# A change to a kernel

A Trainium2 kernel in raw Bass. Each change is traced through the code before it is run; then its result is given, and at the end why.

## The inputs

From the reference program:

~~~python
kernel_name = 'mk_prb_d2_jaxref_r8_5c1fb0'
~~~

The reference program's inputs, by name, type and shape:

~~~text
L0_attn_x: float32 [16, 256, 128]
L0_attn_q_w: float32 [128, 128]
L0_attn_q_b: float32 [128]
L0_attn_k_w: float32 [128, 128]
L0_attn_k_b: float32 [128]
L0_attn_v_w: float32 [128, 128]
L0_attn_v_b: float32 [128]
L0_attn_out_w: float32 [128, 128]
L0_attn_out_b: float32 [128]
L0_attn_proj: float32 [32, 8]
L0_attn_gamma: float32 [128]
L0_attn_beta: float32 [128]
L0_ffn_wqkv: float32 [2, 128, 1536]
L0_ffn_q_scale: float32 [2, 64]
L0_ffn_k_scale: float32 [2, 64]
L0_ffn_wo: float32 [2, 512, 128]
L0_ffn_ln_g: float32 [2, 128]
L0_ffn_ln_b: float32 [2, 128]
L0_ffn_w1: float32 [2, 128, 682]
L0_ffn_b1: float32 [2, 682]
L0_ffn_w2: float32 [2, 341, 128]
L0_ffn_b2: float32 [2, 128]
L1_attn_Wk: float32 [128, 128]
L1_attn_bk: float32 [128]
L1_attn_Wq: float32 [128, 128]
L1_attn_bq: float32 [128]
L1_attn_Wv: float32 [128, 128]
L1_attn_bv: float32 [128]
L1_attn_Wo: float32 [128, 128]
L1_attn_bo: float32 [128]
L1_ffn_Wr: float32 [128, 8]
L1_ffn_rb: float32 [8]
L1_ffn_W1: float32 [8, 128, 256]
L1_ffn_W2: float32 [8, 256, 128]
L1_ffn_W3: float32 [8, 128, 256]
L1_ffn_Ws1: float32 [128, 256]
L1_ffn_Ws2: float32 [256, 128]
L1_ffn_Ws3: float32 [128, 256]
~~~

## The kernel

This version passes the check below. Parts that the changes do not touch are left out, as marked.

~~~python
from contextlib import ExitStack
import numpy as np
import concourse.bass as bass
from concourse import mybir
ALU = mybir.AluOpType
ACT = mybir.ActivationFunctionType
AX = mybir.AxisListType
F32 = mybir.dt.float32
BF16 = mybir.dt.bfloat16
I32 = mybir.dt.int32
P = 128
BATCHES, SEQ, D = 16, 256, 128
G = 2
T = G * SEQ
TT = T // P
TURNS = BATCHES // G
FH, FD, FM = 16, 8, 32
LH, LD, WIN, DEPTH = 8, 64, 64, 2
INNER = LH * LD
HID = int(D * 4 * 2 / 3)
HC = [(0, 128), (128, 128), (256, HID - 256)]
AH, AD = 16, 8
# ... lines 23 to 27 left out
COUNTS = {
    "xnT_ps": 1, "favor_qk_ps": 2, "favor_map_ps": 8, "favor_v_ps": 1, "favor_score_ps": 32,
    "favor_pv": 8, "favor_den": 2, "favor_out_ps": 1,
    "loc_raw_ps": 16, "loc_ss_ps": 4, "loc_sum_ps": 2, "loc_rT_ps": 2, "loc_rb_ps": 8, "loc_v_ps": 8,
    "loc_max_ps": 16, "loc_nmT_ps": 4, "loc_sT_ps": 32, "loc_den": 8, "loc_pv": 8, "loc_wo_ps": 4,
# ... lines 33 to 37 left out
    "x_kept": 1, "xnT": 1, "hT": 4, "favor_qk": 2, "favor_sq": 2, "favor_phi": 8, "favor_sums": 2, "att_sums": 2,
    "loc_sq": 16, "loc_ss": 2, "loc_rT": 2, "loc_v": 8, "loc_nmT": 4, "loc_p": 32,
    "glu_h": 8, "glu_sq": 2, "glu_gain": 1, "glu_gate": 6,
    "xn2T": 1, "att_qk": 2, "att_part1": 1, "att_part2": 1, "att_nmT": 1, "att_p": 32, "route_exp": 1, "moe_silu": 18,
    "route_T": 1, "moe_w": 8,
    "xn": 1, "favor_v": 1, "favor_p": 32, "favor_att": 2, "favor_res": 1,
# ... lines 44 to 46 left out
    "x1": 1, "xn2": 1, "att_v": 1, "att_rec": 2, "att_mx": 32, "att_nm": 1, "att_o": 2, "route_l": 1, "route_w": 1,
    "moe_h": 18, "result": 1,
    "vec_step": 1, "route_d": 1, "moe_base": 1,
    "loc_rot": 16, "favor_done": 1, "att_rest": 1, "att_part3": 1, "moe_xw": 8,
    "stack_in": 26 * 16, "nm_out": 16, "nm_in": 32,
}
def consts():
# ... lines 54 to 58 left out
    c["block8"] = ((p[:, None] % 32) // FD == p[None, :] // FM).astype(f)
# ... lines 60 to 104 left out
def build(nc, w, x, out):
    with ExitStack() as ctx:
        def sb(name, shape, dt=F32):
            return ctx.enter_context(nc.sbuf_tensor(name, shape, dt))
        bank = [ctx.enter_context(nc.psum_tensor(f"bank{i}", [P, 512], F32)) for i in range(8)]
        sem = {n: ctx.enter_context(nc.semaphore(n)) for n in COUNTS}
# ... lines 111 to 117 left out
        W = {}
# ... lines 119 to 125 left out
        fbias = sb("fbias", [P, 2])
# ... lines 127 to 137 left out
        st = sb("st", [P, TT, 6])
        mv = sb("mv", [P, TT, 2])
        st_in = sb("st_in", [P, TT, 6])
        mv_in = sb("mv_in", [P, TT, 2])
        rs_in = sb("rs_in", [P, TT])
        xn = sb("xn", [P, TT, D])
        xnT = sb("xnT", [P, T])
        hT = sb("hT", [P, G, SEQ + 1])
        rs = sb("rs", [P, 64])
# ... lines 147 to 152 stand in the diff
        heads = sb("heads", [P, G, 2 * SEQ])
        res = sb("res", [P, TT, D])
        lsq = sb("lsq", [P, 2, T])
        lc = sb("lc", [P, 8, T])
        ls = sb("ls", [P, 2, T])
# ... lines 158 to 164 stand in the diff
        loT = mh
        xB = sb("xB", [P, T])
        cen = sb("cen", [P, T])
        csq = lsq[:, 0, :]
        gate = ls
        glu_gates = [ls[:, 0, :], ls[:, 1, :], lsq[:, 1, :]]
        hid = fqs[:, 0:3, :]
        xn2T = sb("xn2T", [P, T])
        lsb = [ls[:, 0, :], ls[:, 1, :], cen[:], xn2T[:]]
        lrec = ls[:, :, 0:SEQ]
        aqk, arest = fqs[:, 0:2, :], fqs[:, 2:4, :]
# ... lines 176 to 188 left out
        xw = [cen[:], xB[:]]
        avz = sb("avz", [P, TT, AH, 32])
        amx = sb("amx", [P, TT, AH])
        anm = sb("anm", [P, TT, 2, AH], BF16)
        anmT = sb("anmT", [2 * AH, T], BF16)
        apr = [x[:, 4 + i, :] for x in (phi, lc) for i in range(4)]
        route = sb("route", [P, 10, TT * EX])
        rsm = sb("rsm", [P, 8, TT])
        silu = sb("silu", [P, 2, T])
# ... lines 198 to 206 stand in the diff
                  6: ((9,), (10,), (11,)), 7: ((12,), (13,), (14, 15))}
        RINGS = {"short": range(0, 6), "long": range(6, 8), "quad": range(0, 4), "norm": range(4, 8), "rows": [4, 7, 5, 6], "wide": [4, 5, 6, 0], "wide1": [4, 5, 7, 0],
                 "five": range(0, 5), "seven": [0, 1, 2, 3, 4, 7, 5], "acc": [6], "tail": [7, 5], "spare": [7]}
# ... lines 210 to 216 stand in the diff
        def job(name, k, freed_by, count, ahead=0):
            ring = ("quad", "wide", "quad", "wide1")[k // 4] if name == "loc_max" else "long" if (name, k) in LONG else RING_OF[name] if name in RING_OF else "short"
            i = RINGS[ring][turns_of[ring] % len(RINGS[ring])]
            turns_of[ring] += 1
            AT[name, k] = (i, last_in[i] if i in last_in else None, ahead)
            last_in[i] = (freed_by, count, ahead, last_in[i] if i in last_in else None)
        def favor_jobs(*slot):
            if slot in FAVOR_AT:
                quad = FAVOR_AT[slot]
                if quad % 4 == 0:
                    job("favor_pv", quad // 4, "favor_att", quad // 4 + 1)
                for n in range(4 * quad, 4 * quad + 4):
                    job("favor_score", n, "favor_p", n + 1)
        def gate_jobs(q):
            for n in (2 * q, 2 * q + 1):
                job("moe_g", n, "moe_silu", n + 1)
        def unit_jobs(q):
            for n in (2 * q, 2 * q + 1):
                job("moe_u", n, "moe_h", n + 1)
        for l in range(DEPTH):
            job("loc_ss", l, "loc_ss", l + 1)
            for c in range(8):
                job("loc_raw", 8 * l + c, "loc_sq", 8 * l + c + 1)
# ... lines 240 to 246 stand in the diff
            favor_jobs(l, "sums")
            job("loc_rT", l, "loc_rT", l + 1)
            favor_jobs(l, "rT")
            for p in range(4):
                job("loc_rb", 4 * l + p, "loc_qk", 8 * l + 2 * p + 2)
                favor_jobs(l, "rb", p)
            for g in range(2):
                for i in range(4):
                    job("loc_max", 8 * l + 4 * g + i, "loc_mx", 8 * l + 4 * g + (i if g == 0 else (i + 1) % 4) + 1)
            job("loc_nmT", 2 * l, "loc_nmT", 2 * l + 1)
            for n in range(5):
                k = 4 * l + n
                if n == 2:
                    job("loc_nmT", 2 * l + 1, "loc_nmT", 2 * l + 2)
# ... lines 261 to 263 left out
                if l == 1 and n == 3:
                    job("favor_out", 0, "favor_res", 1)
                if n >= 1:
                    job("loc_den", k - 1, "loc_rec", k)
                    job("loc_pv", k - 1, "loc_o", k)
            for b in range(G):
                job("loc_wo", 2 * l + b, "loc_x", 2 * l + b + 1)
            if l == 0:
                favor_jobs(l, "mean")
                job("glu_mean", l, "glu_cen", l + 1)
                job("glu_var", l, "glu_var", l + 1)
                favor_jobs(l, "var")
                job("glu_rb", l, "glu_hn", l + 1)
                favor_jobs(l, "gain")
# ... lines 278 to 280 left out
            else:
                job("glu_cen", 0, "glu_sq", 2)
                for c in range(3):
                    job("glu_g", 3 + c, "glu_gs", c + 1)
                    job("glu_a", 3 + c, "glu_as", c + 1)
                    if c == 0:
                        job("glu_var", 1, "glu_var", 2)
                    if c == 1:
# ... lines 289 to 296 stand in the diff
            job("att_qk", i, "att_qk", i + 1)
        job("att_v", 0, "att_v", 1)
        def weight_job(q):
            job("moe_w", q, "moe_w", q)
        def max_jobs(q, part):
            for pair in MAX_AT[q][part] if q in MAX_AT else ():
                for i in (2 * pair, 2 * pair + 1):
                    job("att_max", i, "att_mx", i + 1)
# ... lines 305 to 311 left out
        weight_job(2)
        unit_jobs(1)
        for q in range(2, EX):
            if q > 2:
                gate_jobs(q)
            max_jobs(q, 0)
            weight_job(q + 1)
            unit_jobs(q)
# ... lines 320 to 327 stand in the diff
                job("att_sT", b * AH + h, "att_p", b * AH + h + 1)
        job("favor_v", 0, "favor_v", 1, ahead=1)
        def bank_of(name, k=0):
            return bank[AT[name, k][0]]
        def counters(eng, it):
            def now(name, count):
                return COUNTS[name] * (it + 1) + count
            def prior(name, count=None):
                return COUNTS[name] * it + (COUNTS[name] if count is None else count)
            def freed(name, k=0):
                i, before, ahead = AT[name, k]
                by, count, turn, held = before if before else last_in[i]
                if turn and before and it + 1 == TURNS and not ahead:
                    by, count, turn, held = held
                turn += it - ahead - (0 if before else 1)
                return sem[by], max(COUNTS[by] * (turn + 1) + count, 1)
            return now, prior, freed
        @block.sync
        def _(sp):
            for n in COUNTS:
                sp.sem_inc(sem[n], COUNTS[n])
# ... lines 349 to 353 left out
            for it in range(TURNS):
                now, prior, freed = counters(sp, it)
                if it + 1 < TURNS:
# ... lines 357 to 364 left out
                for level, ready in enumerate(("att_part1", "att_part2", "att_part3")):
# ... lines 366 to 371 left out
                sp.wait_ge(sem["att_nmT"], now("att_nmT", 1))
# ... lines 373 to 381 left out
            sp.wait_ge(stored, 16 * (TURNS + 1))
        N_LOADS = len(W)
        @block.gpsimd
        def _(pool):
            pool.wait_ge(loaded, 16 * N_LOADS)
            nc.gpsimd.memset(hT[:], 0.0).then_inc(started, 1)
# ... lines 388 to 390 left out
            for i in range(4):
                o = 16 * (i % 2) + FD
                nc.gpsimd.memset(avz[:, :, 4 * i:4 * i + 4, o:o + FD], 1.0).then_inc(started, 1)
# ... lines 394 to 396 left out
            for it in range(TURNS):
                now, prior, freed = counters(pool, it)
# ... lines 399 to 409 left out
                pool.wait_ge(sem["result"], prior("result"))
                nc.gpsimd.tensor_tensor(x1[:], x_in[:], W["rows"][:, 3, :].unsqueeze(1).broadcast_to([P, TT, D]),
# ... lines 412 to 414 left out
                nc.gpsimd.tensor_tensor(parts[:, :, 2, :], arest, parts[:, :, 1, :],
                                        ALU.subtract).then_inc(sem["att_part3"], 1)
# ... lines 417 to 422 left out
        def _(pe):
# ... lines 424 to 432 left out
            for i, weights in enumerate((W["fw"], W["aw"])):
# ... lines 434 to 443 left out
            pe.wait_ge(started, 9)
            I = W["ident"]
            def transpose4(o, src, name):
                for j in range(TT):
                    last = nc.tensor.transpose(o[:, j * P:(j + 1) * P], src[:, j, :], I[:])
                last.then_inc(sem[name], 1)
            def turn_input(it):
                now, prior, freed = counters(pe, it)
# ... lines 452 to 464 stand in the diff
                o = bank_of("favor_v")
                for j in range(TT):
                    last = mm(o[:, j * P:(j + 1) * P], xnT[:, j * P:(j + 1) * P], W["fw"][:, 2, :],
                              start=True, stop=True)
                last.then_inc(sem["favor_v_ps"], 1)
            def att_project(it, b):
                now, prior, freed = counters(pe, it)
                pe.wait_ge(sem["att_o"], now("att_o", b + 1))
                for j in (2 * b, 2 * b + 1):
                    for side in range(2):
                        q0 = side * SEQ + j % 2 * P
                        last = mm(bank_of("final")[:, j * P:(j + 1) * P], heads[:, b, q0:q0 + P],
                                  W["aw"][:, 3 + side, :], start=False, stop=(side == 1), skip_group_check=True)
# ... lines 478 to 484 stand in the diff
                def favor_map(w_):
                    pe.wait_ge(sem["favor_sq"], now("favor_sq", w_ + 1))
                    for c in range(4):
                        pe.wait_ge(*freed("favor_map", 4 * w_ + c))
                    for c in range(4):
                        r = slice(32 * c, 32 * c + 32)
                        mm(bank_of("favor_map", 4 * w_ + c)[:], projblk[r, :], fqk[r, w_, :], start=True, stop=False)
                    for c in range(4):
                        r = slice(32 * c, 32 * c + 32)
                        mm(bank_of("favor_map", 4 * w_ + c)[:], sqblk[r, :], fsq[r, w_, :],
                           start=False, stop=True).then_inc(sem["favor_map_ps"], 1)
                def favor_score(quad):
                    b, c = divmod(quad, 4)
# ... lines 498 to 510 left out
                def favor_pv(quad):
                    b, c = divmod(quad, 4)
                    if c == 0:
                        pe.wait_ge(*freed("favor_pv", b))
                        pe.wait_ge(sem["favor_v"], now("favor_v", 1))
# ... lines 516 to 528 left out
                def favor_heads(*slot):
                    if slot in FAVOR_AT:
                        favor_score(FAVOR_AT[slot])
                    if slot in FAVOR_PV:
                        favor_pv(FAVOR_PV[slot])
                def favor_project():
                    pe.wait_ge(*freed("favor_out"))
                    o = bank_of("favor_out")
                    pe.wait_ge(sem["favor_att"], now("favor_att", 2))
                    for j in range(TT):
                        b, t = divmod(j, 2)
                        for side in range(2):
                            q0 = side * SEQ + t * P
                            last = mm(o[:, j * P:(j + 1) * P], heads[:, b, q0:q0 + P], W["fw"][:, 3 + side, :],
                                      start=(side == 0), stop=(side == 1))
                    last.then_inc(sem["favor_out_ps"], 1)
                for l in range(DEPTH):
                    h = hT[:, :, 0:SEQ]
# ... lines 547 to 552 stand in the diff
                        pe.wait_ge(sem["loc_sq"], now("loc_sq", 8 * l + 4 * g + 4))
                        for qk in range(2):
                            for ab in range(2):
                                r0 = 64 * qk + 32 * ab
                                last = mm(bank_of("loc_ss", l)[r0:r0 + 32, :], W["sumrow"][:, g, :], sq4[2 * qk + ab],
                                          start=(g == 0), stop=(g == 1), skip_group_check=True)
                        last.then_inc(sem["loc_ss_ps"], 1)
                    for p, (qk, g) in enumerate(PAIRS):
                        for ab in range(2):
                            n, c = 8 * l + 2 * p + ab, 4 * qk + 2 * g + ab
                            pe.wait_ge(*freed("loc_raw", n))
                            mm(bank_of("loc_raw", n)[:], W["wqkv"][:, l, c * P:(c + 1) * P], h,
                               start=True, stop=True).then_inc(sem["loc_raw_ps"], 1)
                        if l == 0 and p % 2 == 0:
                            favor_map(p // 2)
                        if it and l == 0 and p == 0:
                            att_project(it - 1, 1)
                        if p == 2:
                            sums(0)
                    def values(j):
                        pe.wait_ge(*freed("loc_v", TT * l + j))
# ... lines 574 to 581 stand in the diff
                    pe.wait_ge(sem["loc_ss"], now("loc_ss", l + 1))
                    for j in range(TT):
                        last = mm(bank_of("loc_sum", l)[:, j * 16:j * 16 + 16], lsq[:, 0, j * P:(j + 1) * P],
                                  W["sumcol"][:], start=True, stop=True)
                    last.then_inc(sem["loc_sum_ps"], 1)
                    values(3)
                    favor_heads(l, "sums")
                    pe.wait_ge(*freed("loc_rT", l))
                    o = bank_of("loc_rT", l).bitcast(BF16)
# ... lines 591 to 596 left out
                    favor_heads(l, "rT")
                    pe.wait_ge(sem["loc_rT"], now("loc_rT", l + 1))
                    for p in range(4):
# ... lines 600 to 602 left out
                        favor_heads(l, "rb", p)
                    for g in range(2):
# ... lines 605 to 610 left out
                        for bt in range(TT):
                            b, t = divmod(bt, 2)
# ... lines 613 to 624 left out
                        if g == 0:
                            favor_heads(l, "nmT")
                    def maxima_rows(g):
                        pe.wait_ge(*freed("loc_nmT", 2 * l + g))
                        o = bank_of("loc_nmT", 2 * l + g).bitcast(BF16)
# ... lines 630 to 636 left out
                    def loc_sT(k):
                        g, b = divmod(k % 4, 2)
# ... lines 639 to 652 left out
                        if k % 2 == 0:
                            pe.wait_ge(sem["loc_nmT"], now("loc_nmT", 2 * l + g + 1))
# ... lines 655 to 661 left out
                    def loc_pv(k):
                        g, b = divmod(k % 4, 2)
# ... lines 664 to 672 left out
                        pe.wait_ge(*freed("loc_pv", k))
                        pe.wait_ge(sem["loc_v"], now("loc_v", TT * (l + 1)))
                        for ab in range(2):
                            for kt, (c0, q0, nq) in enumerate(spans):
                                for i in range(4):
                                    d0 = (4 * g + i) * LD + ab * HALF
                                    last = mm(bank_of("loc_pv", k)[32 * i:32 * i + 32, ab * SEQ + q0:ab * SEQ + q0 + nq],
                                              lv[:, 2 * b + kt, d0:d0 + HALF], lp[4 * (k % 2) + i][:, c0:c0 + nq],
                                              start=(ab == 0 and kt == 0), stop=(kt == 1), skip_group_check=True)
                        last.then_inc(sem["loc_pv"], 1)
                    for n in range(5):
# ... lines 684 to 692 left out
                        if n >= 1:
                            loc_pv(k - 1)
# ... lines 695 to 702 left out
                    if l == 0:
                        favor_heads(l, "mean")
# ... lines 705 to 714 left out
                        favor_heads(l, "var")
# ... lines 716 to 722 left out
                        favor_heads(l, "gain")
# ... lines 724 to 731 left out
                    else:
                        pe.wait_ge(*freed("glu_cen"))
                        for b in range(G):
                            pe.wait_ge(sem["glu_h"], now("glu_h", 6 + 2 * b))
                            last = mm(bank_of("glu_cen")[:, b * SEQ:(b + 1) * SEQ], W["center"][:], hT[:, b, 0:SEQ],
# ... lines 737 to 773 left out
                            mm(o[:, j * P:(j + 1) * P], I[:], x1[:, j, :], start=False, stop=False, skip_group_check=True)
                        for c, (r0, m) in enumerate(HC):
                            pe.wait_ge(sem["glu_hid"], now("glu_hid", 4 + c))
                            for j in range(TT):
                                last = mm(o[:, j * P:(j + 1) * P], hid[0:m, c, j * P:(j + 1) * P],
                                          W["w2"][0:m, 1, c, :], start=False, stop=(c == 2), skip_group_check=True)
                    last.then_inc(sem["glu_out_ps"], 1)
                    if l == 0:
# ... lines 782 to 788 stand in the diff
                transpose4(o, ftm, "xn2T_ps")
                pe.wait_ge(sem["xn2T"], now("xn2T", 1))
                pe.wait_ge(*freed("route"))
                o = bank_of("route")
                for j in range(TT):
                    last = mm(o[:, j * EX:(j + 1) * EX], xn2T[:, j * P:(j + 1) * P], W["wr"][:],
                              start=True, stop=True)
                last.then_inc(sem["route_ps"], 1)
# ... lines 797 to 800 left out
                pe.wait_ge(*freed("att_v"))
                o = bank_of("att_v")
# ... lines 803 to 835 left out
                def att_max(pair):
                    b, hh = divmod(pair, AH // 2)
# ... lines 838 to 867 left out
                expert_unit(1)
                for q in range(2, EX):
                    if q > 2:
                        expert_gate(q)
                    att_maxes(q, 0)
                    expert_weight(q + 1)
                    expert_unit(q)
                    att_maxes(q, 1)
# ... lines 876 to 881 stand in the diff
                for j in range(TT):
                    last = nc.tensor.transpose(o[0:2 * AH, j * P:(j + 1) * P],
                                               anm[:, j, :, :].rearrange("p a h -> p (a h)"), W["ident4"][:, 0:P])
# ... lines 885 to 890 stand in the diff
                    b, hh = divmod(pair, AH // 2)
                    t = b * SEQ
                    for odd in range(2):
                        pe.wait_ge(*freed("att_sT", 2 * pair + odd))
                    for kt in range(2):
                        for odd in range(2):
                            o = bank_of("att_sT", 2 * pair + odd)
                            r = slice(64 * odd, 64 * odd + STACK + 2)
# ... lines 899 to 902 left out
                def att_pv(quad):
                    b, i = divmod(quad, 4)
                    if i == 0:
                        pe.wait_ge(*freed("att_pv", b))
                        pe.wait_ge(sem["att_v"], now("att_v", 1))
# ... lines 908 to 920 left out
                for pair in range(G * AH // 2 + 2):
                    if pair < G * AH // 2:
                        att_sT(pair)
# ... lines 924 to 929 left out
                if it + 1 < TURNS:
# ... lines 931 to 934 left out
        def _(act):
            A = nc.scalar.activation
            act.wait_ge(prep, 14)
            act.wait_ge(started, 9)
            def shifted(src, name, k):
                A(hT[0:64, :, 0:SEQ], src[0:64, :].rearrange("p (b t) -> p b t", b=G), ACT.Copy).then_inc(sem[name], 1)
                A(hT[64:P, :, 1:SEQ + 1], src[64:P, :].rearrange("p (b t) -> p b t", b=G), ACT.Copy).then_inc(sem[name], 1)
            def turn_input(it):
                now, prior, freed = counters(act, it)
# ... lines 944 to 966 stand in the diff
                    for c in range(8):
                        n = 8 * l + c
                        act.wait_ge(sem["loc_c"], now("loc_c", n + 1))
                        if c >= 4:
                            act.wait_ge(sem["loc_ss_ps"], now("loc_ss_ps", 2 * l + 1))
                        A(sq4[c % 4], bank_of("loc_raw", n)[:], ACT.Square).then_inc(sem["loc_sq"], 1)
                        if l == 0 and c % 4 == 1:
                            if c == 1:
                                act.wait_ge(sem["att_pv"], prior("att_pv"))
                            for i in range(c - 1, c + 3):
                                act.wait_ge(sem["favor_map_ps"], now("favor_map_ps", i + 1))
                                A(phi[:, i, :], bank_of("favor_map", i)[:], ACT.Exp, bias=phibias[:, 0:1]).then_inc(
# ... lines 979 to 985 stand in the diff
                            act.wait_ge(sem["loc_pv"], now("loc_pv", 4))
                        A(lv[:, j, :], bank_of("loc_v", n)[:], ACT.Copy).then_inc(sem["loc_v"], 1)
                    if l == 0:
                        act.wait_ge(sem["favor_v_ps"], now("favor_v_ps", 1))
                        act.wait_ge(sem["att_pv"], prior("att_pv"))
                        spread_values("favor_v")
                    act.wait_ge(sem["loc_rT_ps"], now("loc_rT_ps", l + 1))
                    A(lrT[:], bank_of("loc_rT", l)[0:48, 0:256].bitcast(BF16), ACT.Copy).then_inc(sem["loc_rT"], 1)
                    act.wait_ge(sem["favor_pv"], now("favor_pv", 4 * l + 4))
                    if l == 0:
                        act.wait_ge(sem["final_ps"], prior("final_ps"))
                    A(heads[:, l, :], bank_of("favor_pv", l)[:], ACT.Copy).then_inc(sem["favor_sums"], 1)
                    for k in range(16 * l, 16 * l + 16):
                        if k % 8 == 0:
                            g = k // 8 % 2
                            act.wait_ge(sem["loc_nmT_ps"], now("loc_nmT_ps", 2 * l + g + 1))
                            A(lnmT[:, g, :], bank_of("loc_nmT", 2 * l + g)[:, 0:256].bitcast(BF16), ACT.Copy).then_inc(
                                sem["loc_nmT"], 1)
                        act.wait_ge(sem["loc_sT_ps"], now("loc_sT_ps", k + 1))
                        if k >= 8:
                            act.wait_ge(sem["loc_pv"], now("loc_pv", k // 4 - 1))
                        A(lp[k % 8], bank_of("loc_sT", k)[:, 0:LSPAN], ACT.Exp).then_inc(sem["loc_p"], 1)
                    for b in range(G):
                        t = slice(b * SEQ, (b + 1) * SEQ)
                        act.wait_ge(sem["loc_x"], now("loc_x", 2 * l + b + 1))
                        A(hT[0:64, b, 0:SEQ], xB[0:64, t], ACT.Copy).then_inc(sem["glu_h"], 1)
                        A(hT[64:P, b, 1:SEQ + 1], xB[64:P, t], ACT.Copy).then_inc(sem["glu_h"], 1)
                    if l == 0:
                        act.wait_ge(sem["glu_cen"], now("glu_cen", l + 1))
                        A(csq, cen[:], ACT.Square).then_inc(sem["glu_sq"], 1)
                        for c, (r0, m) in enumerate(HC):
# ... lines 1017 to 1020 left out
                            A(gate[0:m, n % 2, :], bank_of("glu_g", n)[0:m, :], ACT.Gelu,
                                    bias=b1s[0:m, 6 * l + 2 * c + 1:6 * l + 2 * c + 2]).then_inc(sem["glu_gate"], 1)
                    else:
                        act.wait_ge(sem["glu_cen_ps"], now("glu_cen_ps", 1))
                        A(csq, bank_of("glu_cen")[:], ACT.Square).then_inc(sem["glu_sq"], 1)
                        act.wait_ge(sem["glu_rb_ps"], now("glu_rb_ps", 2))
                        A(cen[:], bank_of("glu_rb", 1)[:], ACT.Copy).then_inc(sem["glu_gain"], 1)
                        for c, (r0, m) in enumerate(HC):
                            act.wait_ge(sem["glu_gs"], now("glu_gs", c + 1))
                            A(glu_gates[c][0:m, :], glu_gates[c][0:m, :], ACT.Gelu,
                              bias=b1s[0:m, 7 + 2 * c:8 + 2 * c]).then_inc(sem["glu_gate"], 1)
                    if l:
                        A(warm[:], W["ident"][:, 0:1], ACT.Exp)
                    if l == 0:
                        act.wait_ge(sem["glu_x"], now("glu_x", 1))
# ... lines 1036 to 1043 stand in the diff
                    act.wait_ge(sem["att_qk_ps"], now("att_qk_ps", i + 1))
                    A(aqk[:, i, :], bank_of("att_qk", i)[:], ACT.Identity, bias=apb[:, i:i + 1],
                      scale=(AD ** -0.5, 1.0)[i]).then_inc(sem["att_qk"], 1)
                act.wait_ge(sem["route_d"], now("route_d", 1))
                A(rsm[:, 4:6, :], rsm[:, 2:4, :], ACT.Exp).then_inc(sem["route_exp"], 1)
                act.wait_ge(sem["att_qk"], now("att_qk", 2))
                act.wait_ge(sem["stack_in"], prior("stack_in"))
                A(parts[:, :, 0, :], aqk, ACT.Copy).then_inc(sem["att_part1"], 1)
                act.wait_ge(sem["att_rest"], now("att_rest", 1))
                A(parts[:, :, 1, :], arest, ACT.Copy).then_inc(sem["att_part2"], 1)
                act.wait_ge(sem["att_v_ps"], now("att_v_ps", 1))
                act.wait_ge(sem["favor_pv"], now("favor_pv", 8))
                spread_values("att_v")
                def gates(q):
                    for n in (2 * q, 2 * q + 1):
# ... lines 1059 to 1061 left out
                        A(silu[:, n % 2, :], bank_of("moe_g", n)[:], ACT.Silu).then_inc(sem["moe_silu"], 1)
                def widen(q):
                    act.wait_ge(sem["moe_w_ps"], now("moe_w_ps", q))
                    if q >= 3:
                        act.wait_ge(sem["moe_xw"], now("moe_xw", q - 2))
                    A(wide_w[q % 2], bank_of("moe_w", q)[:], ACT.Copy).then_inc(sem["moe_w"], 1)
                gates(0)
                act.wait_ge(sem["route_T_ps"], now("route_T_ps", 1))
                A(wT, bank_of("route_T")[0:3 * EX, 0:256].bitcast(BF16), ACT.Copy).then_inc(sem["route_T"], 1)
# ... lines 1071 to 1084 stand in the diff
                        act.wait_ge(sem["att_pv"], now("att_pv", k // 4 - 1))
                    A(apr[k % 8], bank_of("att_sT", k)[:], ACT.Exp).then_inc(sem["att_p"], 1)
                    if k == 21:
                        act.wait_ge(sem["att_pv"], now("att_pv", 4))
                        act.wait_ge(sem["favor_out_ps"], now("favor_out_ps", 1))
                        A(heads[:, 0, :], bank_of("att_pv", 0)[:], ACT.Copy).then_inc(sem["att_sums"], 1)
                act.wait_ge(sem["att_pv"], now("att_pv", 8))
                A(heads[:, 1, :], bank_of("att_pv", 1)[:], ACT.Copy).then_inc(sem["att_sums"], 1)
        @block.vector
        def _(dve):
# ... lines 1095 to 1102 left out
            made(V.tensor_scalar(fbias[:], W["cols"][:, 0:2], FD ** -0.5, None, ALU.mult))
# ... lines 1104 to 1121 left out
            V.tensor_tensor(W["rows"][:, 3, :], W["rows"][:, 3, :], W["rows"][:, 6, :], ALU.add)
            for i, r in enumerate((1, 5)):
                V.tensor_tensor(W["rows"][:, r, :], bank[3][:, i * D:(i + 1) * D], W["rows"][:, r, :], ALU.add)
# ... lines 1125 to 1130 left out
            def link(ins):
                step[0] += 1
                ins.then_inc(sem["vec_step"], 1)
                dve.wait_ge(sem["vec_step"], COUNTS["vec_step"] + step[0])
# ... lines 1135 to 1152 left out
            def scale(src, dst, at):
# ... lines 1154 to 1157 left out
            def norm(src, dst, eps):
# ... lines 1159 to 1161 left out
                return scale(src, dst, 0)
            def by_row(i):
                return W["rows"][:, i, :].unsqueeze(1).broadcast_to([P, TT, D])
# ... lines 1165 to 1176 left out
            def input_scale(it):
                now, prior, freed = counters(dve, it)
# ... lines 1179 to 1182 left out
            def turn_output(it):
                now, prior, freed = counters(dve, it)
# ... lines 1185 to 1193 left out
            for it in range(TURNS):
                now, prior, freed = counters(dve, it)
                def favor_out(b):
# ... lines 1197 to 1200 left out
                def favor_heads(*slot):
                    if slot in FAVOR_AT:
                        quad = FAVOR_AT[slot]
                        if quad >= 2:
                            dve.wait_ge(sem["favor_pv"], now("favor_pv", quad - 1))
                        for n in range(4 * quad, 4 * quad + 4):
                            dve.wait_ge(sem["favor_score_ps"], now("favor_score_ps", n + 1))
                            V.tensor_tensor(fpt[n % 8], bank_of("favor_score", n)[:, 0:384], W["causal"][:],
                                            ALU.mult).then_inc(sem["favor_p"], 1)
                for l in range(DEPTH):
                    for p, (qk, g) in enumerate(PAIRS):
# ... lines 1212 to 1217 left out
                        if p == 0:
                            if l:
                                dve.wait_ge(sem["loc_sT_ps"], now("loc_sT_ps", 16))
                            else:
                                dve.wait_ge(sem["att_pv"], prior("att_pv"))
                        V.tensor_tensor(v3(lc[:, c, :]), raw[0], tab(0), ALU.mult)
                        if m >= 2:
                            dve.wait_ge(sem["loc_rot"], now("loc_rot", 2 * m - 2))
                        V.tensor_tensor(part[1], raw[0], tab(3), ALU.mult).then_inc(sem["loc_c"], 1)
                        dve.wait_ge(sem["loc_raw_ps"], now("loc_raw_ps", 2 * m + 2))
                        V.tensor_tensor(part[0], raw[1], tab(1), ALU.mult)
                        V.tensor_tensor(v3(lc[:, c + 1, :]), raw[1], tab(2), ALU.mult).then_inc(sem["loc_c"], 1)
# ... lines 1230 to 1235 stand in the diff
                    link(rsqrt(64))
                    r3, rest = rs[:, 0:64].rearrange("p (j h) -> p j h", j=TT), ra[:, 0:64].rearrange(
                        "p (j h) -> p j h", j=TT)
                    link(V.tensor_copy(lr3[:, :, 0, :], r3))
                    link(V.tensor_tensor(rest, r3, lr3[:, :, 0, :], ALU.subtract))
                    link(V.tensor_copy(lr3[:, :, 1, :], rest))
                    V.tensor_tensor(lr3[:, :, 2, :], rest, lr3[:, :, 1, :], ALU.subtract).then_inc(sem["loc_rs"], 1)
                    favor_heads(l, "sums")
                    favor_heads(l, "rT")
                    for p, (qk, g) in enumerate(PAIRS):
# ... lines 1246 to 1250 left out
                        favor_heads(l, "rb", p)
# ... lines 1252 to 1262 left out
                    favor_out(l)
                    for n in range(4):
                        k = 4 * l + n
                        g, b = divmod(n, 2)
# ... lines 1267 to 1269 left out
                        dve.wait_ge(sem["loc_pv"], now("loc_pv", k + 1))
                        V.tensor_tensor(loT[:, 2 * g:2 * g + 2, b * SEQ:(b + 1) * SEQ],
                                        bank_of("loc_pv", k)[:].rearrange("p (a t) -> p a t", a=2),
                                        lrec[:, k % 2, :].unsqueeze(1).broadcast_to([P, 2, SEQ]),
                                        ALU.mult).then_inc(sem["loc_o"], 1)
                        if k == 5:
                            dve.wait_ge(sem["favor_out_ps"], now("favor_out_ps", 1))
                            dve.wait_ge(stored, it * 16 + 16)
                            V.tensor_tensor(res[:], bank_of("favor_out")[:].rearrange("p (t d) -> p t d", t=TT), xn[:],
# ... lines 1279 to 1281 left out
                            if it + 1 < TURNS:
                                input_scale(it + 1)
                    for b in range(G):
                        n, t = 2 * l + b, slice(b * SEQ, (b + 1) * SEQ)
                        dve.wait_ge(sem["loc_wo_ps"], now("loc_wo_ps", n + 1))
                        V.tensor_tensor(xB[:, t], bank_of("loc_wo", n)[:, 0:SEQ], (xB if l else xnT)[:, t],
                                        ALU.add).then_inc(sem["loc_x"], 1)
                    if l == 0:
                        dve.wait_ge(sem["glu_mean_ps"], now("glu_mean_ps", l + 1))
                        dve.wait_ge(sem["glu_h"], now("glu_h", 4))
                        V.tensor_tensor(cen[:].rearrange("p (b t) -> p b t", b=G), hT[:, :, 0:SEQ],
                                              bank_of("glu_mean", l)[:].rearrange("p (b t) -> p b t", b=G),
                                              ALU.subtract).then_inc(sem["glu_cen"], 1)
                    favor_heads(l, "mean")
                    if l:
                        moments(res)
                        link(V.tensor_scalar(ra[:, TT:2 * TT], mv[:, :, 1], 1e-6, None, ALU.add))
                        for j in range(TT):
                            ins = V.scalar_tensor_tensor(res[:, j, :], res[:, j, :], mv[:, j, 0:1], W["rows"][:, 2, :],
                                                         ALU.subtract, ALU.mult)
                        link(ins)
                    elif it + 1 < TURNS:
# ... lines 1304 to 1307 left out
                    rsqrt(2 * TT if l or it + 1 < TURNS else TT).then_inc(sem["glu_rs"], 1)
                    if l == 0 and it + 1 < TURNS:
                        dve.wait_ge(sem["glu_rs"], now("glu_rs", 1))
                        input_root()
                    favor_heads(l, "var")
# ... lines 1313 to 1319 left out
                    if l == 0:
                        dve.wait_ge(sem["glu_rb_ps"], now("glu_rb_ps", l + 1))
                        V.tensor_tensor(cen[:], cen[:], bank_of("glu_rb", l)[:], ALU.mult).then_inc(sem["glu_hn"], 1)
                        favor_heads(l, "gain")
# ... lines 1324 to 1361 left out
                norm(bank_of("glu_out", 1)[:].rearrange("p (t d) -> p t d", t=TT), ftm, 1e-5).then_inc(sem["xn2"], 1)
# ... lines 1363 to 1370 left out
                link(V.tensor_tensor(choice, logits, W["rb"][:].unsqueeze(1).broadcast_to([P, TT, EX]), ALU.add))
# ... lines 1372 to 1412 left out
                def att_reduces(q, part):
                    for pair in MAX_AT[q][part] if q in MAX_AT else ():
                        for n in (2 * pair, 2 * pair + 1):
                            b, h = divmod(n, AH)
# ... lines 1417 to 1438 left out
                if it + 1 == TURNS:
                    turn_output(it)
_WEIGHTS = None
def kernel(**inputs):
# ... lines 1443 to 1453 left out
    a["fw"] = np.stack([g("L0_attn_" + n) for n in ("q_w", "k_w", "v_w", "out_w")], 1)
    def sides(m):
        n = m.shape[1]
        o = np.zeros((2, 4, 2, 16, n), np.float32)
        o[:, :, :, 0:FD] = m.reshape(2, 2, 4, FD, n).transpose(0, 2, 1, 3, 4)
        return o.reshape(2, P, n).transpose(1, 0, 2)
    a["fw"] = np.concatenate([a["fw"][:, 0:3], sides(a["fw"][:, 3])], 1)
    a["projT"] = np.tile(g("L0_attn_proj").T, (P // FD, 1))
# ... lines 1462 to 1474 left out
    a["rows"] = spread(np.stack([g("L0_attn_v_b"), g("L0_attn_out_b"), g("L0_attn_gamma"), g("L0_attn_beta"),
                                 g("L1_attn_bv"), g("L1_attn_bo"), g("L0_ffn_b2")[1]]))
    wqkv = g("L0_ffn_wqkv").transpose(1, 0, 2)
    halves = wqkv[:, :, 0:2 * INNER].reshape(D, DEPTH, 2, 2, 4, 2, HALF).transpose(0, 1, 2, 3, 5, 4, 6)
    a["wqkv"] = np.concatenate([halves.reshape(D, DEPTH, 2 * INNER), wqkv[:, :, 2 * INNER:]], 2)
# ... lines 1480 to 1493 left out
    a["rb"] = spread(g("L1_ffn_rb"))
# ... lines 1495 to 1513 left out
~~~

## The check

Each version is built for the chip and then run in the instruction-level simulator with its race detector on. The run must end, and the outputs must be finite and agree with the reference within bounds. A version can fail by a data race, a semaphore race, a deadlock, NaN or inf, wrong values, a read of memory that it has not written, or a refusal by the build. The simulator fills memory that was never written with NaN and refuses most reads of bytes that still belong to an earlier tile.

## Change 1, to the kernel above

~~~diff
--- before.py
+++ after.py
@@ -147,6 +147,7 @@
         ra = sb("ra", [P, 64])
         rt = sb("rt", [P, 64])
         fqs = sb("fqs", [P, 4, T])
+        fqk, fsq = fqs[:, 0:2, :], fqs[:, 2:4, :]
         phi = sb("phi", [P, 8, T])
         fp = sb("fp", [P, 4, 384])
         ftm = sb("ftm", [P, TT, D])
@@ -158,7 +159,6 @@
         lr3 = sb("lr3", [P, TT, 8, 16], BF16)
         lrT = sb("lrT", [48, T], BF16)
         lv = sb("lv", [P, TT, INNER])
-        fqk, fsq = lv[:, 0:2, :], lv[:, 2:4, :]
         lmx = sb("lmx", [P, TT, 4, 2])
         lnm = sb("lnm", [P, 2, TT, 4, 32], BF16)
         lnmT = sb("lnmT", [P, 2, T], BF16)
@@ -198,9 +198,10 @@
         sq4 = [lsq[:, 0, :], lsq[:, 1, :], silu[:, 0, :], silu[:, 1, :]]
         dnm = nc.dram_tensor("dnm", [2, AH, T], BF16, kind="Internal").ap()
         block = ctx.enter_context(nc.Block())
-        FAVOR_AT = {(0, "sums"): 0, (0, "rT"): 1, (0, "rb", 0): 2, (0, "rb", 2): 3,
+        EARLY = 2
+        FAVOR_AT = {(0, "raws"): 0, (0, "sums"): 1, (0, "rb", 0): 2, (0, "rb", 2): 3,
                     (0, "mean"): 4, (0, "var"): 5, (0, "gain"): 6, (1, "sums"): 7}
-        FAVOR_PV = {(0, "rT"): 0, (0, "rb", 0): 1, (0, "rb", 2): 2, (0, "nmT"): 3,
+        FAVOR_PV = {(0, "sums"): 0, (0, "rb", 0): 1, (0, "rb", 2): 2, (0, "nmT"): 3,
                     (0, "var"): 4, (0, "gain"): 5, (0, "out"): 6, (1, "nmT"): 7}
         ORDER = [EX] + list(range(EX))
         MAX_AT = {3: ((), (0,), (1, 2)), 4: ((3,), (4,), (5,)), 5: ((6,), (7,), (8,)),
@@ -210,7 +211,7 @@
         RING_OF = {"favor_pv": "long", "att_pv": "tail", "loc_ss": "long",
                    "loc_sT": "quad", "loc_wo": "quad", "loc_den": "norm", "final": "acc",
                    "route_T": "seven", "moe_g": "seven", "moe_w": "seven", "moe_u": "seven", "att_max": "seven",
-                   "att_nmT": "seven", "favor_v": "spare", "att_v": "acc", "att_sT": "five", "loc_pv": "norm", "loc_nmT": "rows", "favor_out": "norm"}
+                   "att_nmT": "seven", "favor_qk": "seven", "favor_v": "spare", "att_v": "acc", "att_sT": "five", "loc_pv": "norm", "loc_nmT": "rows", "favor_out": "norm"}
         turns_of = {n: 0 for n in RINGS}
         LONG = [("glu_var", 1), ("glu_rb", 1)]
         last_in, first_in, AT = {}, {}, {}
@@ -240,7 +241,8 @@
                 if l == 0 and c % 4 == 1:
                     for i in range(c - 1, c + 3):
                         job("favor_map", i, "favor_phi", i + 1)
-            for j in range(TT - 1):
+            favor_jobs(l, "raws")
+            for j in range(0 if l else EARLY, TT - 1):
                 job("loc_v", TT * l + j, "loc_v", TT * l + j + 1)
             job("loc_sum", l, "loc_sum", l + 1)
             job("loc_v", TT * l + TT - 1, "loc_v", TT * l + TT)
@@ -289,8 +291,8 @@
                         job("glu_rb", 1, "glu_gain", 1)
             job("glu_out", l, "x1" if l else "glu_x", 1)
         job("xnT", 0, "hT", 2, ahead=1)
-        for i in range(2):
-            job("favor_qk", i, "favor_qk", i + 1, ahead=1)
+        for j in range(EARLY):
+            job("loc_v", j, "loc_v", j + 1, ahead=1)
         job("xn2T", 0, "xn2T", 1)
         job("route", 0, "route_l", 1)
         for i in range(2):
@@ -320,8 +322,10 @@
             max_jobs(q, 1)
             max_jobs(q, 2)
         gate_jobs(EX)
+        job("favor_qk", 0, "favor_qk", 1, ahead=1)
         job("att_nmT", 0, "att_nmT", 1)
         unit_jobs(EX)
+        job("favor_qk", 1, "favor_qk", 2, ahead=1)
         for b in range(G):
             job("att_pv", b, "att_o", b + 1)
             for h in range(AH):
@@ -452,13 +456,20 @@
                 pe.wait_ge(*freed("xnT"))
                 pe.wait_ge(sem["xn"], now("xn", 1))
                 transpose4(bank_of("xnT"), xn, "xnT_ps")
-            def favor_queries(it):
+            def favor_query(it, i):
                 now, prior, freed = counters(pe, it)
                 pe.wait_ge(sem["xnT"], now("xnT", 1))
-                for i in range(2):
-                    pe.wait_ge(*freed("favor_qk", i))
-                    o = bank_of("favor_qk", i)
-                    mm(o[:], W["fw"][:, i, :], xnT[:], start=True, stop=True).then_inc(sem["favor_qk_ps"], 1)
+                pe.wait_ge(*freed("favor_qk", i))
+                o = bank_of("favor_qk", i)
+                mm(o[:], W["fw"][:, i, :], xnT[:], start=True, stop=True).then_inc(sem["favor_qk_ps"], 1)
+            def early_values(it):
+                now, prior, freed = counters(pe, it)
+                pe.wait_ge(sem["hT"], now("hT", 2))
+                for j in range(EARLY):
+                    pe.wait_ge(*freed("loc_v", j))
+                    b, t = divmod(j, 2)
+                    mm(bank_of("loc_v", j)[:], hT[:, b, t * P:(t + 1) * P],
+                       W["wqkv"][:, 0, 2 * INNER:3 * INNER], start=True, stop=True).then_inc(sem["loc_v_ps"], 1)
             def favor_values(it):
                 now, prior, freed = counters(pe, it)
                 pe.wait_ge(*freed("favor_v"))
@@ -478,7 +489,10 @@
                 if b == G - 1:
                     last.then_inc(sem["final_ps"], 1)
             turn_input(0)
-            favor_queries(0)
+            early_values(0)
+            for i in range(2):
+                favor_query(0, i)
+            pe.wait_ge(sem["favor_qk"], COUNTS["favor_qk"] + 2)
             favor_values(0)
             for it in range(TURNS):
                 now, prior, freed = counters(pe, it)
@@ -547,6 +561,7 @@
                     pe.wait_ge(sem["hT"], now("hT", 2 * (l + 1)))
                     if it == 0 and l == 0:
                         pe.wait_ge(sem["favor_qk"], now("favor_qk", 2))
+                        pe.wait_ge(sem["loc_v"], now("loc_v", EARLY))
                     def sums(g):
                         if g == 0:
                             pe.wait_ge(*freed("loc_ss", l))
@@ -574,8 +589,10 @@
                         b, t = divmod(j, 2)
                         mm(bank_of("loc_v", TT * l + j)[:], hT[:, b, t * P:(t + 1) * P],
                            W["wqkv"][:, l, 2 * INNER:3 * INNER], start=True, stop=True).then_inc(sem["loc_v_ps"], 1)
-                    values(0)
-                    values(1)
+                    if l:
+                        values(0)
+                        values(1)
+                    favor_heads(l, "raws")
                     sums(1)
                     values(2)
                     pe.wait_ge(*freed("loc_sum", l))
@@ -782,7 +799,7 @@
                         favor_heads(l, "out")
                 if it + 1 < TURNS:
                     turn_input(it + 1)
-                    favor_queries(it + 1)
+                    early_values(it + 1)
                 pe.wait_ge(*freed("xn2T"))
                 o = bank_of("xn2T")
                 pe.wait_ge(sem["xn2"], now("xn2", 1))
@@ -876,6 +893,8 @@
                     expert_out(q - 1)
                     att_maxes(q, 2)
                 expert_gate(EX)
+                if it + 1 < TURNS:
+                    favor_query(it + 1, 0)
                 pe.wait_ge(*freed("att_nmT"))
                 o = bank_of("att_nmT").bitcast(BF16)
                 pe.wait_ge(sem["att_nm"], now("att_nm", 1))
@@ -885,6 +904,8 @@
                 last.then_inc(sem["att_nmT_ps"], 1)
                 expert_unit(EX)
                 expert_out(EX - 1)
+                if it + 1 < TURNS:
+                    favor_query(it + 1, 1)
                 expert_out(EX)
                 pe.wait_ge(sem["nm_in"], now("nm_in", 32))
                 def att_sT(pair):
@@ -944,23 +965,30 @@
                 act.wait_ge(sem["xnT_ps"], now("xnT_ps", 1))
                 A(xnT[:], bank_of("xnT")[:], ACT.Copy).then_inc(sem["xnT"], 1)
                 shifted(bank_of("xnT"), "hT", 0)
-                for i in range(2):
-                    act.wait_ge(sem["favor_qk_ps"], now("favor_qk_ps", i + 1))
-                    A(fqk[:, i, :], bank_of("favor_qk", i)[:], ACT.Identity, bias=fbias[:, i:i + 1],
-                            scale=FD ** -0.5).then_inc(sem["favor_qk"], 1)
+            def early_value(it, j):
+                now, prior, freed = counters(act, it)
+                act.wait_ge(sem["loc_v_ps"], now("loc_v_ps", j + 1))
+                A(lv[:, j, :], bank_of("loc_v", j)[:], ACT.Copy).then_inc(sem["loc_v"], 1)
             def spread_values(name):
                 z = avz[:].rearrange("p j (a s k) e -> p (j a) s k e", a=2, s=2)
                 v = bank_of(name)[:].rearrange("p (x s k d) -> p x s k d", x=2 * TT, s=2, k=4)
                 for s in range(2):
                     last = A(z[:, :, s, :, 16 * s:16 * s + AD], v[:, :, s], ACT.Copy)
                 last.then_inc(sem[name], 1)
-            def query_squares(it):
+            def queries(it):
                 now, prior, freed = counters(act, it)
+                act.wait_ge(sem["att_part3"], prior("att_part3"))
+                for i in range(2):
+                    act.wait_ge(sem["favor_qk_ps"], now("favor_qk_ps", i + 1))
+                    A(fqk[:, i, :], bank_of("favor_qk", i)[:], ACT.Identity, bias=fbias[:, i:i + 1],
+                      scale=FD ** -0.5).then_inc(sem["favor_qk"], 1)
                 for i in range(2):
                     act.wait_ge(sem["favor_qk"], now("favor_qk", i + 1))
                     A(fsq[:, i, :], fqk[:, i, :], ACT.Square).then_inc(sem["favor_sq"], 1)
             turn_input(0)
-            query_squares(0)
+            for j in range(EARLY):
+                early_value(0, j)
+            queries(0)
             for it in range(TURNS):
                 now, prior, freed = counters(act, it)
                 for l in range(DEPTH):
@@ -979,7 +1007,7 @@
                                     sem["favor_phi"], 1)
                     act.wait_ge(sem["loc_ss_ps"], now("loc_ss_ps", 2 * l + 2))
                     A(lsq[:, 0, :], bank_of("loc_ss", l)[:], ACT.Copy).then_inc(sem["loc_ss"], 1)
-                    for j in range(TT):
+                    for j in range(0 if l else EARLY, TT):
                         n = TT * l + j
                         act.wait_ge(sem["loc_v_ps"], now("loc_v_ps", n + 1))
                         if l:
@@ -1036,8 +1064,12 @@
                         shifted(xB, "hT", 2)
                 if it + 1 < TURNS:
                     turn_input(it + 1)
+                if it + 1 < TURNS:
+                    early_value(it + 1, 0)
                 act.wait_ge(sem["xn2"], now("xn2", 1))
                 A(x1[:].rearrange("p t d -> p (t d)"), bank_of("glu_out", 1)[:], ACT.Copy).then_inc(sem["x1"], 1)
+                if it + 1 < TURNS:
+                    early_value(it + 1, 1)
                 act.wait_ge(sem["xn2T_ps"], now("xn2T_ps", 1))
                 A(xn2T[:], bank_of("xn2T")[:], ACT.Copy).then_inc(sem["xn2T"], 1)
                 for i in range(2):
@@ -1071,14 +1103,14 @@
                 widen(1)
                 gates(1)
                 for q in range(2, EX + 1):
-                    if q == 3 and it + 1 < TURNS:
-                        query_squares(it + 1)
                     widen(q)
                     gates(q)
                     if q == EX:
                         act.wait_ge(sem["att_nmT_ps"], now("att_nmT_ps", 1))
                         act.wait_ge(sem["nm_out"], prior("nm_out"))
                         A(anmT[:], bank_of("att_nmT")[0:2 * AH, 0:256].bitcast(BF16), ACT.Copy).then_inc(sem["att_nmT"], 1)
+                if it + 1 < TURNS:
+                    queries(it + 1)
                 for k in range(G * AH):
                     act.wait_ge(sem["att_sT_ps"], now("att_sT_ps", k + 1))
                     if k >= 8:
@@ -1230,6 +1262,7 @@
                         if m == 0:
                             if it:
                                 turn_output(it - 1)
+                    favor_heads(l, "raws")
                     dve.wait_ge(sem["loc_sum_ps"], now("loc_sum_ps", l + 1))
                     V.tensor_scalar(ra[:, 0:64], bank_of("loc_sum", l)[:, 0:64], 1e-24, None, ALU.max).then_inc(sem["loc_sum"], 1)
                     dve.wait_ge(sem["loc_sum"], now("loc_sum", l + 1))
~~~

### Trace

1. Hunks in order.
 - `fqk, fsq` move from `lv` to `fqs[:, 0:2]`, `fqs[:, 2:4]`.
 - `EARLY = 2`; quad 0 of scores moves to slot "raws", quad 1 to "sums"; `favor_pv` 0 moves to "sums".
 - `favor_qk` joins ring "seven".
 - Jobs: a "raws" slot is added; layer-0 `loc_v` 0, 1 become `ahead=1` jobs after `xnT`; `favor_qk` 0 goes after the last gates and 1 after the last units.
 - PE: `favor_query(it, i)`, `early_values(it)`, new prologue, added waits at it 0, layer-0 `values(0)`, `values(1)` dropped, new call sites.
 - ACT: `early_value`, `queries` (waits `att_part3`), new call sites, `loc_v` loop starts at EARLY.
 - DVE: `favor_heads(l, "raws")`.

2. Do the `fqs` bytes carry live data when `queries(it+1)` writes? Visible owners are `hid` and `aqk, arest`. `act.wait_ge(sem["att_part3"], prior("att_part3"))` with counters of turn it+1 asks for 1*(it+1)+1 = it+2, which is the value after turn it. The Pool subtraction behind it is the printed last reader of `arest`; it comes after `att_rest`, which ACT itself awaited. `hid` was overwritten by `aqk` and `arest` earlier still. At it 0 the wait is 1, met by the initial `sp.sem_inc`. Lines 176 to 188 could alias `fqs` again; they are left out and nothing rests on them.

3. In the other direction, layer-0 `hid` of the next turn overwrites `fqk`/`fsq`. Their printed readers are ACT's squares and the `favor_map` matmuls, and the chain `favor_map_ps` -> `favor_phi` -> quad 0's scores -> DVE `favor_score_ps` comes before the GLU of that layer. This order is closed by the data chain.

4. Are `lv` rows 0, 1 written while `loc_pv` of layer 1 still reads them? ACT's `early_value(it+1, 0)` follows the layer-1 `glu_h` copies, which wait `loc_x` 4; DVE's `loc_x` follows `loc_wo_ps`, which follows `loc_o`, which follows `dve.wait_ge(sem["loc_pv"], now("loc_pv", k + 1))` with k = 7. All eight reads are done. `loc_v` counts: early increments are 1, 2; layer 0 adds 3, 4; layer 1 adds 5 to 8: total 8 = COUNTS.

5. `hT` and `xnT` lifetimes. `early_values` waits `hT` 2, written by ACT from the `xnT` bank. `xnT` must survive to the late `favor_query`; it already survives to `(xB if l else xnT)` in the next turn's layer 0.

6. Banks of ring "short" (6 banks), taking the left-out lines 278 to 280 as three `glu_g`/`glu_a` pairs. Layer 0: 16 raws and maps (0 to 15), quad 0 16 to 19, `loc_v` 2 at 20, `loc_sum` 21, `loc_v` 3 at 22, quad 1 23 to 26, `loc_rT` 27, rb and quads 2, 3 28 to 39, quad 4 40 to 43, `glu_mean` 44, `glu_var` 45, quad 5 46 to 49, `glu_rb` 50, quad 6 51 to 54, GLU 55 to 60, `glu_out` 61. Layer 1: 62 to 91. `xnT` 92 is bank 2, `loc_v` 0 bank 3, `loc_v` 1 bank 4, `xn2T` 5, `route` 0, `att_qk` 1 and 2.

7. Banks of "seven" = [0,1,2,3,4,7,5]. Before `favor_qk` 0 come `route_T` 1, `moe_g` 18, `moe_w` 8, `moe_u` 16, `att_max` 32: 75. 75 mod 7 = 5 gives bank 7. `att_nmT` bank 5, units banks 0, 1, `favor_qk` 1 is job 79, index 2, bank 2.

8. Prologue: `freed` at it 0 refers to turn -1 and is met at once, so it does not protect turn-0 jobs from one another. Does anything collide? `loc_v` uses 3, 4; `favor_qk` uses 7, 2. Bank 2 also held `xnT`, but `early_values` waited `hT` 2, after all ACT reads of that bank. Bank 7 is shared with `favor_v`; the new `pe.wait_ge(sem["favor_qk"], COUNTS["favor_qk"] + 2)` stands between. Before the layer loop, `loc_v` 2 and `favor_qk` 2 are awaited, so banks 0 to 5 are clean. DVE's use of `bank[3]` in preparation precedes its part in `xn`; where `xn` is written is left out.

9. Steady turn, MoE side. PE issues gate EX, query 0, `att_nmT`, unit EX, out EX-1, query 1, out EX: the job order. `favor_qk` 1 follows job 72, bank 2, an `att_max` freed by `att_mx`, which precedes `att_nm`. Only four seven-ring jobs follow query 0, so none needs its bank before ACT reaches `queries`. ACT's order is gates(EX), `anmT` copy, `queries`, then the exps; both `favor_qk_ps` come from PE before `att_sT`. No cycle.

10. Successors: `att_pv` 0 (bank 7) and `att_sT` 2 (bank 2) wait `favor_qk` of turn it+1: 2*(it+2)+count, which `queries(it+1)` reaches. In the last turn `by, count, turn, held = held` falls back to the earlier `att_max` occupant, a non-ahead job. Banks 3 and 4 in "seven" after `loc_v`: the fallback is the layer-1 GLU job. `att_qk` 1 after `xnT`: likewise.

11. ACT runs `early_value` 0 before `x1` and 1 after it. PE's `early_values` needs `hT` only, and predecessors 87, 88 (`glu_gs`, `glu_as`). `x1` waits `xn2`, which depends on `glu_out` already issued. This ends without a cycle.

12. "raws" slot. Scores 0 to 3 (16 to 19) follow maps 4 to 7 (10 to 13), freed by `favor_phi`, which ACT issues after its square c = 5; that square needs `sums(0)`, issued at p == 2. `loc_v` 2 follows raw 6, `loc_sum` raw 7, both freed by `loc_sq`. `loc_v` 3 follows score 0: `favor_p` 1, written by DVE before it waits `loc_sum_ps`. Quad 1 follows scores 1 to 3 and `loc_v` 2.

13. `favor_pv(0)` at "sums" waits `favor_v`; ACT spreads it after `loc_v` 2, 3, whose matmuls precede "sums" on PE. It also needs `favor_p` 4, done at "raws". DVE's quad 2 needs `favor_pv` 1, satisfied. On DVE "sums" and "rT" were adjacent, so only quad 0's writes to `fpt[0..3]` come earlier; the definition of `fpt` is left out.

14. New operands: `fqs` is fp32 SBUF, ACT reads PSUM and writes SBUF, matmuls of 512 fp32 columns fill one 2 KiB bank, as the Trainium skill's PSUM page allows. `fqs` already exists, so no space is added.

15. Weighing: no fault follows from the printed lines. The riskiest access is the reuse of `fqs` by `queries`, closed by the `att_part3` wait; next is the prologue's bank 7, closed by the added `favor_qk` wait. The remaining doubt sits in hidden aliases of `fqs` and `fpt`. The forecast is that the version passes; a data race would be the likeliest alternative.

Verdict before the run: it passes the check (chance of passing: 80 in 100).

### Result

The version passed the check.

## Why change 1 passed

A near version failed with a data race:

~~~text
PsumBankConflict: PSUM bank conflict (core 0): Activation READ(bank7) and the earlier PE WRITE(bank7) both use PSUM bank 7, partitions 0-31, and nothing orders them: the earlier instruction is PE instruction #30 and engine Activation is only synchronized with PE instructions through #25.
Prior Instruction I-993 :  PE Matmult out=[dt.float32@bank7_set+384:[[512, 128], [1, 128]]] in=[dt.float32@w_fw_set+256:[[640, 128], [1, 128]], dt.float32@xnT_set+384:[[512, 128], [1, 128]]] start_tensor_calc=True stop_tensor_calc=True tile_size=(128, 128) tile_position=(0, 0)  update:S[favor_v_ps]++1
[cut]
~~~

From that version to this one:

~~~diff
--- before.py
+++ after.py
@@ -493,4 +493,5 @@
             for i in range(2):
                 favor_query(0, i)
+            pe.wait_ge(sem["favor_qk"], COUNTS["favor_qk"] + 2)
             favor_values(0)
             for it in range(TURNS):
~~~

The riskiest place is the prologue on PSUM bank 7. The change moves `favor_qk` from the default "short" ring (banks 0 to 5) to "seven". Its job 0 is the 76th there: 75 mod 7 = 5, and entry 5 of the list is 7. `favor_v` uses "spare", `[7]`.

`favor_values(0)` does wait on `freed("favor_v")`, but its predecessor in that bank is `att_pv` 0, freed by `att_o`. At turn 0 that asks for `att_o` >= 1, and the initial `sp.sem_inc` already gave 2. So nothing orders PE's `favor_v` write after ACT's read of `favor_qk` 0. The added `pe.wait_ge(sem["favor_qk"], COUNTS["favor_qk"] + 2)` does, because ACT increments that semaphore on each read.

The near version lacks only this line. Its message names a PE write that updates `favor_v_ps` on bank 7 and an Activation read of bank 7; that read is `favor_qk` 0, because the named write is the fourth `favor_v` matmul, #30, so #26 is `favor_qk` 1 and #25, the last that Activation had awaited, is `favor_qk` 0. The deciding rule, that engines sharing a bank and quadrant must be ordered, comes from the message, and the Trainium skill's PSUM page agrees. In the kernel before the change, `favor_qk` never used bank 7. For each later turn, `att_pv` 0 of the turn before waits that turn's `favor_qk` through `freed`.

On a chip. No chip run of this version is shown, and a pass in the simulator leaves that open.

The trace in hindsight. The forecast was right. Step 8 decided it: it put `favor_qk` 0 in bank 7, found `favor_v` there, saw that `freed` is met at once on turn 0, and closed it with the added wait. Step 7's 75 jobs and bank 7 recount correctly, and the message confirms the bank.

One placement in step 8 is false: "Before the layer loop, `loc_v` 2 and `favor_qk` 2 are awaited". The `loc_v` wait stands inside the loop, under `if it == 0 and l == 0`; `favor_qk` 2 is awaited both before and inside.

Step 6 assumed lines left out; steps 2, 8 and 13 name hidden aliases or orders. The pass settles for the simulator the doubts over `fqs` and `fpt`.

To carry over. When a change moves PSUM jobs to another bank ring, recount the bank of each first-turn job, and check that every prologue pair sharing a bank is ordered by a real wait, since waits aimed at a previous turn are already met by the initial semaphore values.
